# A change to a kernel

A Trainium2 kernel in raw Bass. Each change is traced through the code before it is run; then its result is given, and at the end why.

## The inputs

From the reference program:

~~~python
kernel_name = 'mk_macaron_d1_jaxref_r8_3e8491'
~~~

The reference program's inputs, by name, type and shape:

~~~text
L0_attn_x: float32 [8, 256, 256]
L0_attn_wq_idx: float32 [256, 2048]
L0_attn_wk_idx: float32 [256, 128]
L0_attn_w_iw: float32 [256, 16]
L0_attn_wq: float32 [256, 2048]
L0_attn_wk: float32 [256, 128]
L0_attn_wv: float32 [256, 128]
L0_attn_wo: float32 [2048, 256]
L0_ffn_gate_w: float32 [256, 8]
L0_ffn_w_gate: float32 [8, 256, 176]
L0_ffn_w_up: float32 [8, 256, 176]
L0_ffn_w_down: float32 [8, 176, 256]
L0_ffn_sw_gate: float32 [256, 352]
L0_ffn_sw_up: float32 [256, 352]
L0_ffn_sw_down: float32 [352, 256]
~~~

## The kernel

This version passes the check below. Parts that the changes do not touch are left out, as marked.

~~~python
import numpy as np
import concourse.bass as bass
import concourse.mybir as mybir
from collections import Counter
from contextlib import ExitStack
T = 2048
D = 256
DW = D + 2
NG = 4
GT = 512
NH = 16
NE = 8
HE = 176
NT = 39
NX = 7
BLOCK = 2432
PLACES = ([4608 + BLOCK * e for e in range(8)], [0, 2432, 4864, 8192, 10624, 13056, 16384, 18816])
ROOM = 2176
SPARE = NE * ROOM
CLEAR = 9
CLEARS = -(-(SPARE // 128 + 1) // CLEAR)
BATCHES = (((0, 1), (2, 3)), ((0, 1), (2,), (3,)))
NEG = -1e30
MARK = -3e38
SCALE = float(128) ** -0.5
EPS = 1e-5
TILES = [(b, h, 384 * b + 128 * h, 128 * (h + 1)) for b in range(2) for h in range(2)]
def order():
    def bring(*names):
        return [("bring", q) for q in names]
    def split(eh, el, *names):
        return [("split", q, eh, el) for q in names]
    def high(*names):
        return [("hi", q, "act") for q in names]
    def low(*names):
        return [("lo", q, "dve") for q in names]
    def lifts(*names):
        return [("lift", q) for q in names if q[3]]
    def centre(key, g, at, *engines):
        k = 4 // len(engines)
        return [("centre", key, g, at, eng, k * i, k) for i, eng in enumerate(engines)]
    def part(n, q):
        return ("ex", n, q // 2, q % 2)
    def scatters(n, *groups):
        return [st for r in range(2) for g in groups for st in
                [("tag", n, g)] * r + [("scatter", n, i, r) for i in range(4 * g, 4 * g + 4)]]
    def marks(n, *groups):
        return [("mark", n, g, 0) for g in groups]
    def spread(n, g, r):
        return [("scatter", n, i, r) for i in range(4 * g, 4 * g + 4)]
# ... lines 51 to 80 left out
    def prefetch(n):
        return [("fetch", n, j) for j in range(NX - 1)]
# ... lines 83 to 100 left out
    def fill1(s, late):
        if (s, late) == (1, 0):
            yield ("tables", 0)
        elif (s, late) == (2, 0):
            yield from [("zfill", 0), ("offs", 0, 7)]
        o, p, q = (0, 0, 2, 4, 6, 8, 11, 14, 16, 16)[s:s + 3]
        if late:
            yield from low(*parts[p:min(q, 9)]) + split("act", "dve", *parts[max(p, 9):max(q, 9)])
        else:
            yield from lifts(*parts[o:p])
        if (s, late) == (7, 1):
            yield from prefetch(0)
    yield from shared(0, [0, 2], fill1, 1)
    def fill2(j):
        names = [("sm", 1)] + [("wqi", k) for k in range(4)]
        if j >= 6 and j % 4 == 2:
            i = (j - 6) // 4
            if i and i <= len(names):
                yield from split("pool", "pool", names[i - 1])
            if i < len(names):
                yield from bring(names[i])
    yield from sparse(0, fill2)
    def weigh(name):
        return bring(name) + split("pool", "pool", name)
# ... lines 125 to 172 left out
    def begin_topk(g):
        left.extend((what, g, b, r) for b in range(2) for what, r in [("best", r) for r in range(4)] + [("mask", 0)])
        return [("causal", g, 0), ("causal", g, 1)]
    def drip(k):
        out = left[:k]
        del left[:k]
        return out
    nextq = [0]
    def ahead_to(U):
        while nextq[0] <= min(U, 63):
            yield ("q", nextq[0])
            nextq[0] += 1
# ... lines 185 to 347 left out
    def fill5(s, late):
        if late and s in (1, 2, 3):
            yield from sums[(0, 0, 1, 4, 6)[s]:(0, 1, 4, 6)[s]]
    yield from shared(1, [3], fill5)
    yield from sums[6:]
def buffer(key, g):
    return {"m0": (0, 1, 2, 3), "a": (1, 1, 1, 1), "q": (4, 4, 4, 4), "m1": (1, 5, 0, 6)}[key][g]
def slot(key, g):
    return {"m0": (0, 1, 2, 3), "a": (0, 1, 1, 1), "q": (0, 0, 0, 1), "m1": (4, 5, 0, 1)}[key][g]
def turned(which, g):
    return "q" if which and g in (1, 2) else "a"
def task(st):
    n, g, i = st[1:4]
    return 3 * ((0, 3, 1, 2), (0, 1, 2, 3))[n][g] + i
# ... lines 362 to 420 left out
    def __init__(self, e):
        self.e, self.had = e, {}
    def wait_ge(self, sem, value):
        if value > self.had.get(sem.name, 0):
            self.e.wait_ge(sem, value)
            self.had[sem.name] = value
def macaron_kernel(nc, x, cst_in, row_in, gw_in, wsh_in, wex_in, wqi_in, ws_in, wiw_in, wq_in, wo_in, out):
# ... lines 428 to 432 left out
    ALU = mybir.AluOpType
    ACT = mybir.ActivationFunctionType
    AX = mybir.AxisListType
# ... lines 436 to 438 left out
    with ctx:
        def sb(name, shape, dt=f32, stack=ctx):
            return stack.enter_context(nc.sbuf_tensor(name, shape, dt))
        def dram(name, shape, dt=f32):
            return nc.dram_tensor(name, shape, dt, kind="Internal").ap()
        def carve(arena, o, shape):
            v = arena[:, o:o + int(np.prod(shape))]
            if len(shape) == 2:
                v = v.rearrange("p (a b) -> p a b", b=shape[1])
            elif len(shape) == 3:
                v = v.rearrange("p (a b c) -> p a b c", b=shape[1], c=shape[2])
            return v
        def f(ap):
            return ap.bitcast(f32)
        X = sb("X", [128, 16, D])
        with ExitStack() as fs:
            XN23 = sb("XN23", [128, 2, 4, DW], f32, fs)
        with ExitStack() as fs:
            RAW = sb("RAW", [128, 31232], f32, fs)
        RT = sb("RT", [128, 7168], f32r)
        RR = sb("RR", [128, 24064], f32r)
        R1 = RR[:, 0:21504]
        RAWT, RAWR = RAW[:, 0:7168], RAW[:, 7168:31232]
        stage = sb("stage", [128, 2, 768])
# ... lines 463 to 468 left out
        SEL = sb("SEL", [128, 16, NE], bf16)
        TOT = sb("TOT", [128, 4, NE], bf16)
        XI = sb("XI", [128, 2, 16], u32)
        IDX = sb("IDX", [128, 8], u32)
# ... lines 473 to 475 left out
        PA = sb("PA", [128, 2816])
        ROW = sb("ROW", [128, 120])
        st6 = sb("st", [128, 16, 6])
        mv = sb("mv", [128, 16, 2])
        nt = sb("nt", [128, 16, 4])
        PS = [ctx.enter_context(nc.psum_tensor(f"ps{i}", [128, 512], f32)) for i in range(8)]
        XG = [dram(f"xg{n}", [SPARE + 128, DW]) for n in range(2)]
        YR = [dram(f"yr{n}", [2 * T + 128 * NT, D]) for n in range(2)]
        XN = carve(PA, 0, (4, DW))
        small = {}
        b = 4 * DW
        for name, shape in (("LG", (16, NE)), ("O1", (16, NE)), ("O2", (16, NE)), ("EX", (16, NE)), ("MS", (16, NE)),
                            ("T1", (16, NE)), ("T2", (16, NE)), ("m1", (16,)), ("m2", (16,)), ("k1", (16,)), ("m1x", (16,)),
                            ("ts8", (NE,)), ("NTI", (NE,)), ("NTF", (NE,)), ("BE", (NE,)), ("IB", (NE,)), ("DE", (NE,)),
                            ("ST2", (NE,)), ("OC", (2,)), ("MM", (NE, NE)), ("gw", (2, NE)), ("wiw", (2, NH)),
                            ("upper", (128,))):
            small[name] = carve(PA, b, shape)
            b += int(np.prod(shape))
        OFF, ROWS, CNTR = (PA[0:1, b + 40 * k:b + 40 * k + num].bitcast(i32) for k, num in enumerate((NT, NT, NE)))
        assert b + 88 <= 2816
        LG, O1, O2, EX, MS, T1, T2, m1, m2, k1, m1x, ts8, NTI, NTF, BE, IB, DE, ST2, OC, MM, gw, wiw, upper = small.values()
        less, first, wt = ROW[:, 0:64], ROW[:, 64:72], ROW[:, 72:80]
        steps, pcol, p128 = [ROW[:, 80:88], ROW[:, 88:96]], ROW[:, 96:97], ROW[:, 97:98]
        token = ROW[:, 98:114]
        class Work:
            def __init__(self, FA, RA):
                F = lambda o, *shape: carve(FA, o, shape)
                self.XF = F(1536, DW)
                self.YS = F(5 * DW, 4, D)
                self.back = F(0, 4, D)
                o = 5 * DW + 4 * D
                self.SM, self.TM = F(o, 2, GT), F(o + 1024, 2, GT)
                self.S, self.G = F(o, 2, 176), F(o + 352, 2, 256)
                self.XS = [F(DW * k + (o + 864 - 5 * DW if k > 4 else 0), DW) for k in range(NX)]
                self.GH, self.GL = carve(RA, 0, (3, GT)), carve(RA, 1536, (3, GT))
                self.XTH, self.XTL = carve(RA, 0, (3, D)), carve(RA, 768, (3, D))
                self.GTH, self.GTL = carve(RA, 1536, (2, D)), carve(RA, 2048, (2, D))
        with ExitStack() as fs:
            M0 = Work(sb("FA1", [128, 4362], f32, fs), sb("RA1", [128, 3072], f32r, fs))
        with ExitStack() as fs:
            A = lambda name, shape, dt=f32: sb(name, shape, dt, fs)
            SP = A("SP", [128, 2, 2, 384])
            W = [PA[:, 2048:2816], A("W", [128, 768])]
            PTH = R1[:, 16384:17152].rearrange("p (h n) -> p h n", h=2)
            PTL = R1[:, 17152:17920].rearrange("p (h n) -> p h n", h=2)
            OH, OL = R1[:, 17920:18432], R1[:, 18432:18944]
            QIH = R1[:, 18944:19200].rearrange("p (b n) -> p b n", b=2)
            QIL = R1[:, 19200:19456].rearrange("p (b n) -> p b n", b=2)
            QH = R1[:, 19456:20480].rearrange("p (r b n) -> p r b n", r=4, b=2)
            QL = R1[:, 20480:21504].rearrange("p (r b n) -> p r b n", r=4, b=2)
            QF = A("QF", [128, 4, 2, 128])
            KF = A("KF", [128, 2, 128])
            KH, KL = A("KH", [128, GT], f32r), A("KL", [128, GT], f32r)
            VH, VL = A("VH", [128, 4, 128], f32r), A("VL", [128, 4, 128], f32r)
            M8 = A("M8", [128, 4, 8])
            NB, SM, RC = (A(q, [128, 2, 4]) for q in ("NB", "SM", "RC"))
            R = A("R", [128, 2, 384])
            with ExitStack() as gs:
                KIH, KIL = sb("KIH", [128, GT], f32r, gs), sb("KIL", [128, GT], f32r, gs)
                IW = sb("IW", [128, 4, NH], f32, gs)
            with ExitStack() as gs:
                K2 = sb("K2", [128, 4, DW], f32, gs)
            I, IM = PA[:, 0:768], PA[:, 768:1536]
            KIF, QIF = carve(PA, 1536, (2, 128)), carve(PA, 1792, (2, 128))
        with ExitStack() as fs:
            FA = sb("FA", [128, 4362], f32, fs)
            M1 = Work(FA, sb("RA", [128, 3072], f32r, fs))
        MOE = [M0, M1]
        BLANK = [M0.XF[:, 0:DW], stage[:, 0, 0:DW]]
        IDLE = stage[:, 1, 0:256].bitcast(bf16)
        LT = [stage[0:2 * NE, 0, 0:GT], stage[0:2 * NE, 1, 256:256 + GT]]
        SHELF = [stage[:, 0, :], stage[:, 1, :]]
        NORMED = [XN, xn, XN23[:, 0], XN23[:, 1], carve(stage[:].rearrange("p a b -> p (a b)"), 0, (4, D)),
                  K2, carve(FA, 0, (4, DW))]
        BACK = [[M0.back, XN[:, :, 0:D]], [carve(RAWR, 1024 * k, (4, D)) for k in range(8)]]
        SLOTS = [(xh[:, k], xl[:, k]) for k in range(2)]
        SLOTS += [(carve(a_, o, (2, GT)), carve(a_, o + 1024, (2, GT)))
                  for a_, o in ((RT, 2064), (RT, 4112), (RT, 4608), (RR, 21504))]
        names = ["x0", "x1", "x2", "x3", "ident", "upper", "gw", "iwl", "row", "full0", "full1", *(f"raw{i}" for i in range(19)), "hi_act", "hi_pool", "lifted",
                 "lo_dve", "lo_pool", "ones", "upperb", "blank", "rstd", "xn_dve", "xn_act", "xt", "xh",
                 "ghi", "gates", "warm", "turnable", "gate", "selected", "cnt", "xi", "cntr", "offc", "offp", "off", "shifted", "expd", "raised", "idx",
                 "weights", "marked", *(f"sct{g}" for g in range(4)), "zf",
                 "gu", "gh",
                 "gl", "down", "xres", "tx", "xth", "hid", "sil", "tg", "gth", "sink", "kproj", "kf", "kh", "val",
                 "vr", "vh", "vl", "iwp", "qip", "qif", "qih", "lgp", "relu", "acc", "causal", "bias", "qp", "qf", "qh",
                 "sc", "exp", "rc", "scaled", "pt", "pth", "ov", "oh", "y", "dve", "pool",
                 *(f"bank{k}" for k in range(8)), *(f"xs{k}" for k in range(NX)), *(f"yst{k}" for k in range(4)),
                 *(f"back{k}" for k in range(8)), *(f"gain{g}" for g in range(4)), *(f"out{g}" for g in range(4))]
        S = {q: ctx.enter_context(nc.semaphore(f"s_{q}")) for q in names}
        block = ctx.enter_context(nc.Block())
        def weight(name):
            what, k = name[0], name[-1]
            if what == "sm":
                return ws_in[:, 256 * k:256 * k + 256], 256, (RR[:, 23552:24064] if k == 2 else
                                                              RT[:, 6144 + 512 * k:6656 + 512 * k])
            if what == "sh":
                return wsh_in[k], 768, (RR, RT)[name[1]][:, 1536 * k:1536 * k + 1536]
            if what == "ex":
                _, n, e, p = name
                w, o = (704, 0) if p == 0 else (512, 704)
                a = PLACES[n][e] + 2 * o
                return wex_in[e][:, o:o + w], w, RR[:, a:a + 2 * w]
            if what == "wqi":
                return wqi_in[k], 512, (RR[:, 15360 + 1024 * k:16384 + 1024 * k] if k > 5 else
                                        RT[:, 1024 * k:1024 * k + 1024])
            src, arena = {"wq": (wq_in, R1), "wo": (wo_in, R1[:, 8192:16384])}[what]
            return src[k], 512, arena[:, 1024 * k:1024 * k + 1024]
# ... lines 583 to 591 left out
        def hi_of(name):
            eng, value = upper_of[name]
            return S["hi_" + eng], value
        def lo_of(name):
            eng, value = stored[name]
            return S["lo_" + eng], value
        def span(m, q):
            return slice(4 * BATCHES[m][q][0], 4 * BATCHES[m][q][-1] + 4)
        def fetches(n, j):
            k = j % NX
            return n * len(range(k, NT, NX)) + j // NX + 1
        def stores(n, j):
            k = j % 4
            return n * len(range(k, NT, 4)) + j // 4 + 1
        def back(m, g, r):
            k = 2 * g + r
            return BACK[m][k], k, 1 + m if k < 2 else 1
        def own(name):
            return name[2] if name[0] == "sh" else 3 + 2 * name[2] + name[3]
        def room(name, w):
            if name[0] == "sh":
                o = 1536 * name[2] + 768
                return (RAWR, RAWT)[name[1]][:, o:o + 768]
            if name[0] == "ex":
                _, n, e, p = name
                o = PLACES[n][e] + (1408 if p else 0) + w
                return RAWR[:, o:o + w]
            return SHELF[landed[name][0]][:, 0:w]
        def arrived(name):
            if name[0] in ("sh", "ex"):
                return S[f"raw{own(name)}"], 16 * (name[1] + 1)
            return S[f"full{landed[name][0]}"], 16 * landed[name][1]
        GU = [st for st in stages if st[0] == "gu"]
        TURNS = {}
# ... lines 626 to 628 left out
        LOGITS = {st[1:3]: st for st in stages if st[0] == ("logits" if st[1:2] == (1,) else "unturn")}
        LAST = [[st for st in stages if st[0] == "count" and st[1] == m][-1] for m in range(2)]
        OFFS = [st for st in stages if st[0] == "offs"]
        PLACED = {(st[1], g): at[st].get("place", 0) + 1 for st in stages if st[0] == "place" for g in BATCHES[st[1]][st[2]]}
        CENTRED = {}
# ... lines 634 to 636 left out
        MARKED = {st[1:]: at[st].get("mark", 0) + 1 for st in stages if st[0] == "mark"}
        WEIGHED = {(st[1], g): at[st].get("choose", 0) + 1 for st in stages if st[0] == "choose"
                   for g in BATCHES[st[1]][st[2]]}
        def returned(m, g, r):
            return YR[m][T * r + 512 * g:T * r + 512 * g + 512, :].rearrange("(p t) d -> p t d", t=4)
        def drained(st, bank):
            return S[f"bank{bank}"], at[st].get(("bank", bank), 0) + 1
        def tm_done(c):
            if c < 0:
                return S["bank2"], 0
            return drained(GU[c], 2 + c % 2)
        def x_split(key, g):
            return [drained(*turn) for turn in TURNS[key, g]]
        def x_unread(key, g):
            if key == "m0":
                return S["gu"], 0
            if key == "a":
                return (S["gu"], (6, 24)[g]) if g < 2 else (S["qip"], 16 * g)
            if key == "q":
                return S["qp"], 16 * g
            return ((S["qip"], 64), (S["qip"], 64), (S["qp"], 48), (S["qp"], 64))[g]
        @block.tensor
        def _(e):
            t = Lane(e)
            regs = {}
            def three(o, pairs, first=True, last=True):
                seq = [q for lh, ll, rh, rl in pairs for q in ((lh, rh), (lh, rl), (ll, rh))]
                for i, (a, c) in enumerate(seq):
                    ins = e.matmul(o, a, c, start=first and i == 0, stop=last and i == len(seq) - 1,
                                   skip_group_check=True)
                return ins
            def plain(o, a, c, start=True, stop=True):
                return e.matmul(o, a, c, start=start, stop=stop, skip_group_check=True)
            def split_x(w, o, h, key, g):
                H, L = SLOTS[slot(key, g)]
                return [(w[:, o + 128 * dc:o + 128 * dc + 128], w[:, h + o + 128 * dc:h + o + 128 * dc + 128],
                         H[:, dc, :], L[:, dc, :]) for dc in range(2)]
            def narrow(bank, key, g, w, k):
                H, L = SLOTS[slot(key, g)]
                for i in range(4):
                    o, tok = 2 * k * i, slice(128 * i, 128 * i + 128)
                    for dc in range(2):
                        plain(PS[bank][:, o:o + 2 * k], H[:, dc, tok], w[:, dc, :], dc == 0, False)
                        ins = plain(PS[bank][:, o:o + k], L[:, dc, tok], w[:, dc, 0:k], False, dc == 1)
                return ins
            def products(bank, b, F, H, L, KXF, KXH, KXL):
                o, kb = PS[bank], slice(256 * b, 256 * b + 256)
                plain(o[:, 0:128], F[:, b, :], KXF[:, b, :])
                return three(o[:, 128:384], [(H[:, b, :], L[:, b, :], KXH[:, kb], KXL[:, kb])])
            for st in stages:
                kind, a, n = st[0], st[1:], at[st]
                def free(bank):
                    t.wait_ge(S[f"bank{bank}"], n.get(("bank", bank), 0))
                    t.wait_ge(S["xres"], n.get(("emptied", bank), 0))
# ... lines 691 to 706 left out
                elif kind == "logits" and a[0] == 0:
# ... lines 708 to 710 left out
                    H, L = SLOTS[slot("m0", g)]
# ... lines 712 to 731 left out
                elif kind == "count":
                    m, q, bank = a
                    groups = BATCHES[m][q]
                    o, num = 4 * groups[0], 4 * len(groups)
                    t.wait_ge(S["selected"], n.get("count", 0) + 1)
                    t.wait_ge(S["ones"], 1)
                    t.wait_ge(S["upperb"], 1)
# ... lines 739 to 743 left out
                    for i in range(num if q else 0):
                        plain(PS[bank][:, 8 * i:8 * i + 8], onesb[:], TOT[:, q, :], False, False)
                    plain(PS[bank][:, 8 * num:8 * num + 8], onesb[:], TOT[:, q + 1, :], True, True).then_inc(S["cnt"], 1)
                elif kind == "offs":
                    m, bank = a
                    t.wait_ge(S["offc"], m + 1)
                    free(bank)
                    plain(PS[bank][0:1, 0:NT], OC[0:NT, 0:1], ident[0:NT, 0:NT])
                    plain(PS[bank][0:1, 64:64 + NT], OC[0:NT, 1:2], ident[0:NT, 0:NT]).then_inc(S["offp"], 1)
                elif kind == "gu":
                    m, g, i = a
# ... lines 755 to 763 left out
                elif kind == "down":
# ... lines 765 to 767 left out
                    GH, GL = MOE[m].GH, MOE[m].GL
# ... lines 769 to 778 left out
                elif kind == "turn_x":
                    m, j = a
                    t.wait_ge(S[f"xs{j % NX}"], 16 * fetches(m, j))
                    bank = j % 2
                    free(bank)
# ... lines 784 to 787 left out
                elif kind == "hidden":
# ... lines 789 to 799 left out
                    for dc in range(2):
                        H, L = (v[:, j % 3, 128 * dc:128 * dc + 128] for v in (MOE[m].XTH, MOE[m].XTL))
# ... lines 802 to 814 left out
                elif kind == "sink":
# ... lines 816 to 819 left out
                    H, L = MOE[m].GTH[:, j % 2, :], MOE[m].GTL[:, j % 2, :]
# ... lines 821 to 825 left out
                elif kind == "project":
# ... lines 827 to 832 left out
                    H, L = SLOTS[slot(key, g)]
# ... lines 834 to 854 left out
                elif kind == "iw":
# ... lines 856 to 859 left out
                    free(1)
                    narrow(1, "a", g, wiws, NH).then_inc(S["iwp"], 1)
                elif kind in ("qi", "q"):
                    g, h = a if kind == "qi" else divmod(a[0], 16)
# ... lines 864 to 871 left out
                elif kind == "l":
# ... lines 873 to 878 left out
                    F, H, L = (QF[:, h % 4], QH[:, h % 4], QL[:, h % 4]) if g < 2 else (QIF, QIH, QIL)
# ... lines 880 to 882 left out
                elif kind == "scores":
                    U = a[0]
# ... lines 885 to 894 left out
                elif kind == "flip_p":
                    U = a[0]
# ... lines 897 to 904 left out
                elif kind == "pv":
                    U = a[0]
# ... lines 907 to 917 left out
                elif kind == "wo":
                    U = a[0]
# ... lines 920 to 939 left out
        def _(e):
            t = Lane(e)
            def copy(o, i):
                return e.activation(o, i, ACT.Copy)
            for st in stages:
# ... lines 945 to 956 left out
                elif kind == "gates":
                    t.wait_ge(S["gw"], 16)
                    copy(gws[:, :, 0:NE], gw).then_inc(S["ghi"], 1)
                    t.wait_ge(S["iwl"], 16)
                    copy(wiws[:, :, 0:NH], wiw).then_inc(S["ghi"], 1)
                elif kind == "centre" and a[3] == "act":
                    key, g, o, _, from_, num = a
                    t.wait_ge(S["rstd"], n["moments"])
                    t.wait_ge(S["xt"], n.get(("flipped", buffer(key, g)), 0))
                    if key == "a":
                        t.wait_ge(S["sct1"], 128)
# ... lines 968 to 991 left out
                elif kind == "shift":
                    r = span(*a)
                    t.wait_ge(S["shifted"], n.get("shift", 0) + 1)
                    e.activation(EX[:, r, :], EX[:, r, :], ACT.Exp).then_inc(S["expd"], 1)
                    e.activation(m2[:, r], m2[:, r], ACT.Exp).then_inc(S["raised"], 1)
                elif kind == "tm":
                    m, g, i = a
# ... lines 999 to 1002 left out
                    t.wait_ge(S["idx"], n.get("turn_x", 0))
                    e.activation(MOE[m].SM[:, s % 2, :], PS[s % 2][:, :], ACT.Silu).then_inc(S[f"bank{s % 2}"], 1)
                elif kind == "gh":
                    m, g, i = a
                    s, c = task(st), n.get("gh", 0)
                    t.wait_ge(*tm_done(c))
                    t.wait_ge(S["down"], c - 2)
                    copy(MOE[m].GH[:, s % 3, :], MOE[m].TM[:, s % 2, :]).then_inc(S["gh"], 1)
                elif kind == "turn_x":
                    m, j = a
# ... lines 1013 to 1015 left out
                    if j == 0:
                        t.wait_ge(S["down"], n["down"])
                    copy(MOE[m].XTH[:, j % 3, :], PS[j % 2][:, 0:256]).then_inc(S["xth"], 1)
                elif kind == "hidden":
                    m, j = a
# ... lines 1021 to 1023 left out
                    if j == 0:
                        t.wait_ge(*tm_done(n["tm"] - 1))
                    e.activation(MOE[m].S[:, j % 2, :], PS[2 + j % 2][:, 0:176], ACT.Silu).then_inc(S["sil"], 1)
                elif kind == "turn_g":
                    m, j = a
                    c = NT * m + j
                    t.wait_ge(S["tg"], c + 1)
                    t.wait_ge(S["sink"], c - 1)
                    copy(MOE[m].GTH[:, j % 2, :], PS[4 + j % 2][:, 0:256]).then_inc(S["gth"], 1)
                elif kind == "sink" and a[1] % 2 == 0:
                    m, j = a
                    t.wait_ge(S["sink"], NT * m + j + 1)
                    t.wait_ge(S[f"yst{j % 4}"], 16 * (stores(m, j) - 1))
                    copy(MOE[m].YS[:, j % 4, :], PS[6][:, 0:256]).then_inc(S["bank6"], 1)
                elif kind == "attention":
                    t.wait_ge(S["down"], n["down"])
# ... lines 1040 to 1045 left out
                elif kind == "project":
                    which, g = a
                    c = n.get("project", 0)
                    XF, XH = ((KIF, KIH), (KF, KH))[which]
# ... lines 1050 to 1063 left out
                elif kind in ("qi", "q"):
                    if kind == "qi":
# ... lines 1066 to 1068 left out
                        if g < 2:
                            F, H = QF[:, h % 4], QH[:, h % 4]
                            t.wait_ge(S["lgp"], 2 * (c - 3))
                        else:
                            F, H = QIF, QIH
                            t.wait_ge(S["lgp"], 2 * c)
                    else:
                        c = a[0]
                        h = c % 16
                        F, H = QF[:, h % 4], QH[:, h % 4]
# ... lines 1079 to 1084 left out
                elif kind == "l":
                    c = n.get("l", 0)
                    for b in range(2):
                        t.wait_ge(S["lgp"], 2 * c + b + 1)
                        t.wait_ge(S["acc"], 4 * c - 2 + 2 * b)
                        if b == 0:
                            t.wait_ge(S["vl"], 2 * n.get("values", 0))
                        e.activation(R[:, b, :], PS[1 + b][:, 0:384], ACT.Relu).then_inc(S[f"bank{1 + b}"], 1)
                elif kind == "scores":
                    U = a[0]
# ... lines 1095 to 1103 left out
                elif kind == "flip_p":
                    U = a[0]
# ... lines 1106 to 1109 left out
                elif kind == "pv":
                    U = a[0]
# ... lines 1112 to 1115 left out
        def _(e):
# ... lines 1117 to 1119 left out
            def then(ins):
                own[0] += 1
                ins.then_inc(S["dve"], 1)
                return own[0]
            def after(value):
                t.wait_ge(S["dve"], value)
            def tt(o, p, q, alu):
                return e.tensor_tensor(o, p, q, alu)
            def ts(o, i, p, q, o1, o2=ALU.bypass):
                return e.tensor_scalar(o, i, p, q, o1, o2) if q is not None else e.tensor_scalar(o, i, p, None, o1)
            for st in stages:
                kind, a, n = st[0], st[1:], at[st]
                def x_ready(key, g):
                    if key == "m0":
                        t.wait_ge(S[f"x{g}"], 16)
                    elif key == "a" and g:
                        t.wait_ge(S[f"gain{g}"], 32)
                    else:
                        t.wait_ge(S["xres"], whole[0 if key == "a" else "a", g])
                if kind == "blank" and a[0] == 0:
                    then(e.memset(TOT[:, 0, :], 0.0))
                    e.memset(onesb[:], 1.0).then_inc(S["ones"], 1)
                    t.wait_ge(S["upper"], 16)
                    e.tensor_copy(upperb[:], upper).then_inc(S["upperb"], 1)
                if kind == "blank":
                    m = a[0]
# ... lines 1146 to 1148 left out
                    t.wait_ge(S["row"], 16)
                    ts(BLANK[m][:, D + 1:D + 2], pcol, float(4 * T + 128 * NT), None, ALU.add).then_inc(S["blank"], 1)
                elif kind == "gates":
                    t.wait_ge(S["ghi"], 1)
                    tt(gws[:, :, NE:2 * NE], gw, f(gws[:, :, 0:NE]), ALU.subtract).then_inc(S["gates"], 1)
                    t.wait_ge(S["ghi"], 2)
                    tt(wiws[:, :, NH:2 * NH], wiw, f(wiws[:, :, 0:NH]), ALU.subtract).then_inc(S["gates"], 1)
                elif kind == "stats":
                    key, first_, num, o = a
# ... lines 1158 to 1189 left out
                elif kind == "centre" and a[3] == "dve":
                    key, g, o, _, from_, num = a
                    t.wait_ge(S["rstd"], n["moments"])
                    t.wait_ge(S["xt"], n.get(("flipped", buffer(key, g)), 0))
                    if key == "a":
                        t.wait_ge(S["sct1"], 128)
# ... lines 1196 to 1206 left out
                elif kind in ("flip", "half"):
                    key, g = a[0:2]
                    H, L = SLOTS[slot(key, g)]
# ... lines 1210 to 1212 left out
                elif kind == "unturn" or kind == "logits" and a[0] == 1:
# ... lines 1214 to 1222 left out
                    after(c)
                    tt(LG[:, 4 * g:4 * g + 4, :], LG[:, 4 * g:4 * g + 4, :], two[:, :, 1, :], ALU.add).then_inc(
                        S[f"bank{bank}"], 1)
                elif kind in ("pick", "sel"):
# ... lines 1227 to 1237 left out
                    for src, top, one in ((LG, m1, O1),) if kind == "pick" else ((MS, m2, O2),):
# ... lines 1239 to 1245 left out
                        after(c)
                        c = then(tt(one[:, r, :], T1[:, r, :], across(k1), ALU.is_equal))
                        after(c)
                        if one is O1:
                            c = then(e.scalar_tensor_tensor(MS[:, r, :], O1[:, r, :], MARK, LG[:, r, :],
                                                            ALU.mult, ALU.add))
                            after(c)
                    if kind == "pick":
                        continue
                    c = then(tt(SEL[:, r, :], O1[:, r, :], O2[:, r, :], ALU.add))
                    after(c)
                    c = then(e.tensor_reduce(ts8, SEL[:, r, :].rearrange("p t e -> p e t"), AX.X, ALU.add))
                    after(c)
                    tt(TOT[:, q + 1, :], TOT[:, q, :], ts8, ALU.add).then_inc(S["selected"], 1)
                elif kind == "place":
                    m, q, bank = a
                    groups = BATCHES[m][q]
                    o, num = 4 * groups[0], 4 * len(groups)
                    r = slice(o, o + num)
                    last = q + 1 == len(BATCHES[m])
                    starts = first.rearrange("p (o e) -> p o e", o=1).to_broadcast([128, num, NE])
                    ps = PS[bank]
                    t.wait_ge(S["cnt"], n.get("place", 0) + 1)
# ... lines 1269 to 1290 left out
                    after(c2)
                    e.tensor_copy(XI[:, 1, r], k1[:, r]).then_inc(S["xi"], 1)
                elif kind == "tables":
                    m = a[0]
# ... lines 1295 to 1315 left out
                    after(c)
                    e.tensor_scalar(OC[:, 1:2], k1[:, 0:1], p128, float(SPARE), ALU.add, ALU.min).then_inc(
                        S["offc"], 1)
                elif kind == "offs":
                    m, bank = a
                    t.wait_ge(S["offp"], m + 1)
                    if m:
                        t.wait_ge(S["hid"], NT)
                        t.wait_ge(S[f"xs{38 % NX}"], 16 * fetches(0, 38))
                    ts(OFF, PS[bank][0:1, 0:NT], float(PLACES[m][0]), None, ALU.add).then_inc(S["off"], 1)
                    e.tensor_copy(ROWS, PS[bank][0:1, 64:64 + NT]).then_inc(S[f"bank{bank}"], 1)
                elif kind == "shift":
# ... lines 1328 to 1332 left out
                    after(c)
                    tt(EX[:, r, :], LG[:, r, :], across(m1), ALU.subtract).then_inc(S["shifted"], 1)
                elif kind == "choose":
                    m = a[0]
# ... lines 1337 to 1346 left out
                    after(c)
                    c = then(ts(W2[:, 0, r], k1[:, r], 0.5, None, ALU.mult))
                    after(c)
                    t.wait_ge(S["raised"], n.get("choose", 0) + 1)
                    tt(W2[:, 1, r], W2[:, 0, r], m2[:, r], ALU.mult).then_inc(S["weights"], 1)
                elif kind == "mark":
                    m, g, r = a
                    rows = NORMED[buffer(f"m{m}", g)]
                    t.wait_ge(S["weights"], WEIGHED[m, g])
                    if r:
                        t.wait_ge(S[f"sct{g}"], 128 * m + 64)
                    c = then(e.tensor_copy(rows[:, :, D], W2[:, r, 4 * g:4 * g + 4]))
                    after(c)
                    ts(rows[:, :, D + 1], token[:, 4 * g:4 * g + 4], float(T * r), None, ALU.add).then_inc(S["marked"], 1)
                elif kind == "tm":
                    m, g, i = a
                    s, c = task(st), n.get("tm", 0)
                    bank = 2 + s % 2
                    t.wait_ge(*drained(GU[c], s % 2))
                    t.wait_ge(S["gu"], 2 * c + 2)
                    t.wait_ge(S["gl"], c - 1)
                    tt(MOE[m].TM[:, s % 2, :], MOE[m].SM[:, s % 2, :], PS[bank][:, :], ALU.mult).then_inc(
                        S[f"bank{bank}"], 1)
                elif kind == "gl":
# ... lines 1371 to 1391 left out
                elif kind == "hidden":
# ... lines 1393 to 1397 left out
                    if j == 0:
                        t.wait_ge(*tm_done(n["tm"] - 1))
                    t.wait_ge(S[f"xs{j % NX}"], 16 * fetches(m, j))
                    w = MOE[m].XS[j % NX][:, D:D + 1]
                    both = lambda v: v.rearrange("p (o c) -> p o c", o=1).to_broadcast([128, 2, 64])
# ... lines 1403 to 1413 left out
                elif kind == "sink" and a[1] % 2 == 1:
                    m, j = a
                    t.wait_ge(S["sink"], NT * m + j + 1)
                    t.wait_ge(S[f"yst{j % 4}"], 16 * (stores(m, j) - 1))
                    e.tensor_copy(MOE[m].YS[:, j % 4, :], PS[7][:, 0:256]).then_inc(S["bank7"], 1)
                elif kind == "sum":
                    m, g, r = a[0:3]
# ... lines 1421 to 1423 left out
                    t.wait_ge(S[f"back{k}"], 16 * fill)
                    t.wait_ge(S["xres"], max(wrote.get(4 * g + i, 0) for i in rows))
                    tt(xs, xs, src[:, rows[0]:rows[-1] + 1, :], ALU.add).then_inc(S["xres"], 1)
                    for i in rows:
                        wrote[4 * g + i] = n["xres"] + 1
# ... lines 1429 to 1436 left out
                elif kind == "project":
                    which, g = a
                    c = n.get("project", 0)
                    XH, XL = ((KIH, KIL), (KH, KL))[which]
# ... lines 1441 to 1455 left out
                elif kind == "iw":
# ... lines 1457 to 1460 left out
                    after(c)
                    tt(IW[:], IW[:], two[:, :, 1, :], ALU.add).then_inc(S["bank1"], 1)
                elif kind in ("qi", "q"):
                    if kind == "qi":
                        g, h = a
                        H, L = (QH[:, h % 4], QL[:, h % 4]) if g < 2 else (QIH, QIL)
                        t.wait_ge(S["qih"], 16 * g + h + 1)
                    else:
                        H, L = QH[:, a[0] % 4], QL[:, a[0] % 4]
# ... lines 1470 to 1516 left out
                elif kind == "scores":
                    U = a[0]
# ... lines 1519 to 1532 left out
                elif kind == "scale":
                    U = a[0]
# ... lines 1535 to 1538 left out
                elif kind == "flip_p":
                    U = a[0]
# ... lines 1541 to 1544 left out
                elif kind == "pv":
                    U = a[0]
                    t.wait_ge(S["oh"], U + 1)
                    tt(OL, PS[5][:, :], f(OH), ALU.subtract).then_inc(S["bank5"], 1)
                elif kind == "wo" and a[0] % 16 >= 14:
                    U = a[0]
# ... lines 1551 to 1557 left out
        def _(e):
            t = Lane(e)
            own = [0]
            def then(ins):
                own[0] += 1
                ins.then_inc(S["pool"], 1)
                t.wait_ge(S["pool"], own[0])
            for st in stages:
                kind, a, n = st[0], st[1:], at[st]
                if kind == "warm" and not n.get("warm", 0):
                    e.memset(stage[:, 1, 0:256], 1.0).then_inc(S["warm"], 1)
                elif kind == "split":
                    name, eh, el = a
                    _, w, dst = weight(name)
                    if eh == "pool":
                        t.wait_ge(*arrived(name))
                        if name[0] in ("sm", "wqi"):
                            t.wait_ge(S["gu"], 18 if name in (("sm", 0), ("wqi", 4), ("wqi", 5)) else 12)
                            t.wait_ge(S["sink"], NT if name in (("wqi", 6), ("wqi", 7), ("sm", 2)) else 0)
                            for g in range(4):
                                t.wait_ge(S[f"sct{g}"], 128)
# ... lines 1579 to 1591 left out
                elif kind == "scatter":
# ... lines 1593 to 1599 left out
                    t.wait_ge(S["marked"], MARKED.get((m, g, r), 0))
                    e.indirect_dma_start(
                        out=XG[m], out_offset=bass.IndirectOffsetOnAxis(ap=XI[:, r, i:i + 1], axis=0),
                        in_=NORMED[buffer(f"m{m}", g)][:, i % 4, :], in_offset=None).then_inc(S[f"sct{g}"], 16)
                elif kind == "turn_x":
                    m, j = a
                    t.wait_ge(S[f"xs{j % NX}"], 16 * fetches(m, j))
                    if j >= 8:
                        t.wait_ge(S[f"yst{j % 4}"], 16 * stores(m, j - 8))
                    e.tensor_scalar(IDX[:, j % 8:j % 8 + 1], pcol, float(2 * T + 128 * j), MOE[m].XS[j % NX][:, D + 1:DW],
                                    ALU.add, ALU.min).then_inc(S["idx"], 1)
                elif kind == "sink":
                    m, j = a
                    t.wait_ge(S["idx"], NT * m + j + 1)
                    t.wait_ge(*drained(st, 6 + j % 2))
                    e.indirect_dma_start(
                        out=YR[m], out_offset=bass.IndirectOffsetOnAxis(ap=IDX[:, j % 8:j % 8 + 1], axis=0),
                        in_=MOE[m].YS[:, j % 4, :], in_offset=None).then_inc(S[f"yst{j % 4}"], 16)
                elif kind == "gain":
                    m, g, r = a
# ... lines 1620 to 1639 left out
                elif kind == "scale":
                    U = a[0]
# ... lines 1642 to 1650 left out
        def _(e):
# ... lines 1652 to 1661 left out
            for st in stages:
# ... lines 1663 to 1677 left out
                elif kind == "clear":
                    t.wait_ge(S["blank"], 2)
                    k, num = a[0], min(CLEAR, SPARE // 128 + 1 - CLEAR * a[0])
                    rows = XG[1][128 * CLEAR * k:128 * (CLEAR * k + num), :].rearrange("(k p) d -> p k d", p=128)
                    e.dma_start(rows, BLANK[1].rearrange("p (o d) -> p o d", o=1).to_broadcast([128, num, DW])).then_inc(
                        S["zf"], 16)
                elif kind == "zfill":
# ... lines 1685 to 1692 left out
                elif kind == "fetch":
# ... lines 1694 to 1698 left out
                    if j >= NX:
                        t.wait_ge(S["tx"], NT * m + j - NX + 1)
                        t.wait_ge(S["idx"], NT * m + j - NX + 1)
                        t.wait_ge(*drained(("hidden", m, j - NX), 2 + (j - NX) % 2))
                    elif j > 4:
                        t.wait_ge(S["gl"], n["gl"])
                    row = e.value_load(ROWS[0:1, j:j + 1], min_val=0, max_val=SPARE)
                    e.dma_start(MOE[m].XS[j % NX], XG[m][bass.ds(row, 128), :]).then_inc(S[f"xs{j % NX}"], 16)
                elif kind == "read":
                    m, g, r = a
# ... lines 1709 to 1723 left out
def kernel(**inputs):
# ... lines 1725 to 1729 left out
    def halves(w):
        return w.reshape(2, 128, w.shape[1]).transpose(1, 0, 2)
    def shared(w):
        w = _np.concatenate([w, _np.zeros((D, 32), w.dtype)], axis=1)
        return halves(w).reshape(128, 2, 3, 128).transpose(2, 0, 1, 3).reshape(3, 128, 256)
    down = _np.concatenate([a["ffn_sw_down"], _np.zeros((32, D), a["ffn_sw_down"].dtype)], axis=0).reshape(3, 128, D)
    wsh = _np.concatenate([shared(a["ffn_sw_gate"]), shared(a["ffn_sw_up"]), down], axis=2)
    def by_pairs(w):
        return halves(w).reshape(128, 2, 8, 2, 128).transpose(2, 0, 3, 1, 4).reshape(8, 128, 512)
# ... lines 1739 to 1765 left out
    for name in arrays:
        arrays[name] = _np.ascontiguousarray(arrays[name])
        args.append(nc.dram_tensor(name, arrays[name].shape, _mybir.dt.from_np(arrays[name].dtype),
                                   kind="ExternalInput").ap())
    args.append(nc.dram_tensor("out_0", (T, D), _mybir.dt.float32, kind="ExternalOutput").ap())
# ... lines 1771 to 1774 left out
~~~

## The check

Each version is built for the chip and then run in the instruction-level simulator with its race detector on. The run must end, and the outputs must be finite and agree with the reference within bounds. A version can fail by a data race, a semaphore race, a deadlock, NaN or inf, wrong values, a read of memory that it has not written, or a refusal by the build. The simulator fills memory that was never written with NaN and refuses most reads of bytes that still belong to an earlier tile.

## Change 1, to the kernel above

~~~diff
--- before.py
+++ after.py
@@ -5,7 +5,7 @@
 from contextlib import ExitStack
 T = 2048
 D = 256
-DW = D + 2
+DW = 272
 NG = 4
 GT = 512
 NH = 16
@@ -486,14 +486,14 @@
         b = 4 * DW
         for name, shape in (("LG", (16, NE)), ("O1", (16, NE)), ("O2", (16, NE)), ("EX", (16, NE)), ("MS", (16, NE)),
                             ("T1", (16, NE)), ("T2", (16, NE)), ("m1", (16,)), ("m2", (16,)), ("k1", (16,)), ("m1x", (16,)),
-                            ("ts8", (NE,)), ("NTI", (NE,)), ("NTF", (NE,)), ("BE", (NE,)), ("IB", (NE,)), ("DE", (NE,)),
+                            ("NTI", (NE,)), ("NTF", (NE,)), ("BE", (NE,)), ("IB", (NE,)), ("DE", (NE,)),
                             ("ST2", (NE,)), ("OC", (2,)), ("MM", (NE, NE)), ("gw", (2, NE)), ("wiw", (2, NH)),
                             ("upper", (128,))):
             small[name] = carve(PA, b, shape)
             b += int(np.prod(shape))
         OFF, ROWS, CNTR = (PA[0:1, b + 40 * k:b + 40 * k + num].bitcast(i32) for k, num in enumerate((NT, NT, NE)))
         assert b + 88 <= 2816
-        LG, O1, O2, EX, MS, T1, T2, m1, m2, k1, m1x, ts8, NTI, NTF, BE, IB, DE, ST2, OC, MM, gw, wiw, upper = small.values()
+        LG, O1, O2, EX, MS, T1, T2, m1, m2, k1, m1x, NTI, NTF, BE, IB, DE, ST2, OC, MM, gw, wiw, upper = small.values()
         less, first, wt = ROW[:, 0:64], ROW[:, 64:72], ROW[:, 72:80]
         steps, pcol, p128 = [ROW[:, 80:88], ROW[:, 88:96]], ROW[:, 96:97], ROW[:, 97:98]
         token = ROW[:, 98:114]
@@ -511,7 +511,7 @@
                 self.XTH, self.XTL = carve(RA, 0, (3, D)), carve(RA, 768, (3, D))
                 self.GTH, self.GTL = carve(RA, 1536, (2, D)), carve(RA, 2048, (2, D))
         with ExitStack() as fs:
-            M0 = Work(sb("FA1", [128, 4362], f32, fs), sb("RA1", [128, 3072], f32r, fs))
+            M0 = Work(sb("FA1", [128, 5 * DW + 3072], f32, fs), sb("RA1", [128, 3072], f32r, fs))
         with ExitStack() as fs:
             A = lambda name, shape, dt=f32: sb(name, shape, dt, fs)
             SP = A("SP", [128, 2, 2, 384])
@@ -527,18 +527,18 @@
             KF = A("KF", [128, 2, 128])
             KH, KL = A("KH", [128, GT], f32r), A("KL", [128, GT], f32r)
             VH, VL = A("VH", [128, 4, 128], f32r), A("VL", [128, 4, 128], f32r)
-            M8 = A("M8", [128, 4, 8])
+            M8 = carve(stage[:, 1, :], 576, (4, 8))
             NB, SM, RC = (A(q, [128, 2, 4]) for q in ("NB", "SM", "RC"))
             R = A("R", [128, 2, 384])
             with ExitStack() as gs:
                 KIH, KIL = sb("KIH", [128, GT], f32r, gs), sb("KIL", [128, GT], f32r, gs)
-                IW = sb("IW", [128, 4, NH], f32, gs)
+                IW = carve(stage[:, 1, :], 512, (4, NH))
             with ExitStack() as gs:
                 K2 = sb("K2", [128, 4, DW], f32, gs)
             I, IM = PA[:, 0:768], PA[:, 768:1536]
             KIF, QIF = carve(PA, 1536, (2, 128)), carve(PA, 1792, (2, 128))
         with ExitStack() as fs:
-            FA = sb("FA", [128, 4362], f32, fs)
+            FA = sb("FA", [128, 5 * DW + 3072], f32, fs)
             M1 = Work(FA, sb("RA", [128, 3072], f32r, fs))
         MOE = [M0, M1]
         BLANK = [M0.XF[:, 0:DW], stage[:, 0, 0:DW]]
@@ -550,7 +550,7 @@
         BACK = [[M0.back, XN[:, :, 0:D]], [carve(RAWR, 1024 * k, (4, D)) for k in range(8)]]
         SLOTS = [(xh[:, k], xl[:, k]) for k in range(2)]
         SLOTS += [(carve(a_, o, (2, GT)), carve(a_, o + 1024, (2, GT)))
-                  for a_, o in ((RT, 2064), (RT, 4112), (RT, 4608), (RR, 21504))]
+                  for a_, o in ((RT, 8 * DW), (RT, 8 * DW + 2048), (RT, 4608), (RR, 21504))]
         names = ["x0", "x1", "x2", "x3", "ident", "upper", "gw", "iwl", "row", "full0", "full1", *(f"raw{i}" for i in range(19)), "hi_act", "hi_pool", "lifted",
                  "lo_dve", "lo_pool", "ones", "upperb", "blank", "rstd", "xn_dve", "xn_act", "xt", "xh",
                  "ghi", "gates", "warm", "turnable", "gate", "selected", "cnt", "xi", "cntr", "offc", "offp", "off", "shifted", "expd", "raised", "idx",
@@ -1254,9 +1254,9 @@
                         continue
                     c = then(tt(SEL[:, r, :], O1[:, r, :], O2[:, r, :], ALU.add))
                     after(c)
-                    c = then(e.tensor_reduce(ts8, SEL[:, r, :].rearrange("p t e -> p e t"), AX.X, ALU.add))
+                    c = then(e.tensor_reduce(T1[:, o, :], SEL[:, r, :].rearrange("p t e -> p e t"), AX.X, ALU.add))
                     after(c)
-                    tt(TOT[:, q + 1, :], TOT[:, q, :], ts8, ALU.add).then_inc(S["selected"], 1)
+                    tt(TOT[:, q + 1, :], TOT[:, q, :], T1[:, o, :], ALU.add).then_inc(S["selected"], 1)
                 elif kind == "place":
                     m, q, bank = a
                     groups = BATCHES[m][q]
@@ -1355,6 +1355,8 @@
                     t.wait_ge(S["weights"], WEIGHED[m, g])
                     if r:
                         t.wait_ge(S[f"sct{g}"], 128 * m + 64)
+                    if buffer(f"m{m}", g) > 3 and r == 0:
+                        then(e.memset(rows[:, :, D + 2:DW], 0.0))
                     c = then(e.tensor_copy(rows[:, :, D], W2[:, r, 4 * g:4 * g + 4]))
                     after(c)
                     ts(rows[:, :, D + 1], token[:, 4 * g:4 * g + 4], float(T * r), None, ALU.add).then_inc(S["marked"], 1)
@@ -1566,6 +1568,8 @@
                 kind, a, n = st[0], st[1:], at[st]
                 if kind == "warm" and not n.get("warm", 0):
                     e.memset(stage[:, 1, 0:256], 1.0).then_inc(S["warm"], 1)
+                    for k in range(4):
+                        then(e.memset(NORMED[k][:, :, D + 2:DW], 0.0))
                 elif kind == "split":
                     name, eh, el = a
                     _, w, dst = weight(name)
@@ -1606,7 +1610,7 @@
                     t.wait_ge(S[f"xs{j % NX}"], 16 * fetches(m, j))
                     if j >= 8:
                         t.wait_ge(S[f"yst{j % 4}"], 16 * stores(m, j - 8))
-                    e.tensor_scalar(IDX[:, j % 8:j % 8 + 1], pcol, float(2 * T + 128 * j), MOE[m].XS[j % NX][:, D + 1:DW],
+                    e.tensor_scalar(IDX[:, j % 8:j % 8 + 1], pcol, float(2 * T + 128 * j), MOE[m].XS[j % NX][:, D + 1:D + 2],
                                     ALU.add, ALU.min).then_inc(S["idx"], 1)
                 elif kind == "sink":
                     m, j = a
~~~

### Trace

1. The diff, hunk by hunk.
- `DW` goes from 258 to 272. It touches `XN23`, `XN`, `K2`, `XG`, `XF`, `XS`, `YS`, `BLANK`, `NORMED` and the offsets of the small tables in `PA`.
- `ts8` leaves the small tables; `T1[:, o, :]` takes its place in "sel".
- `FA1` and `FA` become `5 * DW + 3072` = 4432 columns (before: 4362).
- `M8` becomes `stage[:, 1, 576:608]` and `IW` becomes `stage[:, 1, 512:576]`.
- `SLOTS` 2 and 3 start at `8 * DW` = 2176 and 4224 of `RT`.
- "mark" gains a VectorE memset of columns 258:272 for buffers above 3, counted on `dve`.
- "warm" gains four GpSimd memsets of columns 258:272 of `NORMED[0..3]`, counted on `pool`.
- "turn_x" on GpSimd reads `XS[...][:, D + 1:D + 2]`.

2. Layout of `PA`. Before, the tables total 7×128 + 4×16 + 7×8 + 2 + 64 + 16 + 32 + 128 = 1258, so `b` = 1032 + 1258 = 2290. After, they total 1250 and `b` = 1088 + 1250 = 2338. `assert b + 88 <= 2816` holds at 2426.
Does a table that was clear of `W[0] = PA[:, 2048:2816]` now fall inside it? Before, `m1x` sat at 1976:1992, `BE` ended at 2024 and `ST2` at 2048. After, `T2` ends at 1984, `m1x` is 2032:2048 and `NTI` starts at 2048. So `NTI` to `ST2` newly alias `W[0]`, as `OC`, `MM`, `gw`, `wiw`, `upper` and `OFF` already did. Their writers and the users of `W` are left out.

3. `Work`. `o` = 1360 + 1024 = 2384; `SM` is 2384:3408 and `TM` is 3408:4432, ending on the new size. `XS[5]` starts at 1360 + (2384 + 864 − 1360) = 3248, where `G` ends (2736 + 512). `XS[6]` is 3520:3792, in range. `XF` is 1536:1808, inside `YS` (1360:2384). `carve(FA, 0, (4, DW))` is 0:1088. All indices fit.

4. `SLOTS`. `XN23` is the first scoped tensor after `X`, 2×4×272 = 2176 columns. The old constant 2064 equals 8×258, and the new start 2176 equals 8×272, so the start follows the size of `XN23`. Slot 2 is 2176:4224 and slot 3 is 4224:6272.
Does slot 3 newly overlap a weight? `weight(("sm", 0))` is `RT[:, 6144:6656]`. The old slot ended at 6160 and already overlapped it by 16 columns. The wait that separates them is `t.wait_ge(S["gu"], 18 if name in (("sm", 0), ...` in the GpSimd "split". That wait is on the count of "gu" matmuls, not on columns, so it covers the wider overlap 6144:6272 too.

5. SBUF total. `xn`, `xh` and `xl` are declared in lines left out, so the total cannot be formed. `FA` and `FA1` each grow by 280 bytes and `K2` by 224. `M8` releases 128 bytes and `IW` 256. A refusal for space is not shown.

6. `T1[:, o, :]` in "sel". The last earlier reader of `T1` is `tt(one[:, r, :], T1[:, r, :], across(k1), ALU.is_equal)`, followed by `after(c)`. The reduce is followed by `after(c)` before the add reads it. The shape is [128, 8], as for `ts8`, and an fp32 SBUF output is legal for VectorE. The add increments `selected`, not `dve`; the next writer of `T1` and the binding of `o` in this branch are left out.

7. GpSimd read in "turn_x". `D + 1:DW` was 257:258, and `D + 1:D + 2` is the same single column. It stays a [128, 1] pointer scalar behind the `xs` wait.

8. Pad columns of `NORMED`, read by `in_=NORMED[...][:, i % 4, :]` over all 272 columns.
For "m0" the buffers are 0, 1, 2, 3. Each memset passes through `then`, which ends in `t.wait_ge(S["pool"], own[0])`. The scatter issues later from the same GpSimd stream, so the pads have landed.
For "m1" the buffers are 1, 5, 0, 6.
- g = 1 (`K2`) and g = 3 (`FA`): the memset increments `dve` to c − 1, the copy to c, and `after(c)` precedes the op that raises `marked`. The scatter waits on `MARKED`.
- g = 0 (`xn`): its declaration is left out.
- g = 2 (`XN = PA[:, 0:1088]`): its pads are overwritten by `I` and `IM` during attention. They hold written data, though not zeros. `MARK` and `NEG` are finite constants.

9. `BLANK`. `BLANK[0] = M0.XF[:, 0:DW]` and `BLANK[1] = stage[:, 0, 0:DW]` are now 272 wide, and "clear" broadcasts `[128, num, DW]`. Only the write of column 257 is printed. The fill in lines 1146 to 1148 is left out, so coverage of 258:272 is not settled here.

10. `IW` and `M8` in `stage[:, 1, 512:608]`. Who else holds these bytes?
- `SHELF[1] = stage[:, 1, :]`; `room` returns `SHELF[...][:, 0:w]`. For the names that use the shelf, `weight` gives w = 256 ("sm") or 512 ("wqi", "wq", "wo"). "sh" and "ex" land in `RAWR` or `RAWT`. Columns 0:512 stop exactly at `IW`.
- `IDLE` is 0:256, clear of both.
- `NORMED[4]` is the flattened `stage` 0:1024, which is `stage[:, 0, :]` plus `stage[:, 1, 0:256]`, clear of both.
- `LT[1] = stage[0:16, 1, 256:768]` overlaps both on partitions 0 to 15.

11. Is `LT[1]` live during attention? `LOGITS` pairs m = 0 with "unturn" and m = 1 with "logits". For m = 1 the printed VectorE branch adds `two[:, :, 1, :]` into `LG`, and no printed line names `LT` after its definition. The first writes of `IW` ("iw") and `M8` come in attention. `IW` follows the `iwp` matmul on key "a". That key's `x_ready` waits on `xres` or `gain{g}`, and its centre waits on `sct1` ≥ 128. The scatters wait on `marked`, which waits on `weights`, downstream of the m = 0 logits. So the m = 0 routing, to which "unturn" belongs, is ordered ahead of the first write by a semaphore chain. The lines that read and write `LT` are left out.

12. Semaphore counts. `pool` gains 4 and `dve` gains 2, both through `own[0]`, which every printed wait takes its value from. `warm` and `marked` keep their counts. GpSimd memset into SBUF is legal. No new wait depends on another engine, so no cycle arises. Does an early write precede the pad memsets on those bytes? `XN` pads end at 1088, below `LG`. `XN23` pads lie below 2176. The printed writers of rows touch columns 256 and 257 only.

13. Weighing. No printed line yields a certain fault. The open points, in order of risk:
- the width of the `BLANK` fill and the shape of `xn` (unwritten read or shape refusal);
- the total SBUF space;
- the new alias of `NTI` to `ST2` with `W[0]`;
- `LT[1]` against `IW` and `M8`.

The riskiest new access is the write of `IW` into `stage[:, 1, 512:576]`. It is closed against the shelf by `SHELF[landed[name][0]][:, 0:w]` with w ≤ 512, and against the m = 0 routing by the `sct1` and `xres` waits. The forecast is a pass, with moderate confidence.

Verdict before the run: it passes the check (chance of passing: 62 in 100).

### Result

The version passed the check. It also gave the right result on a Trainium2 chip.

## Why change 1 passed

A near version read memory that it had not written, or went out of bounds:

~~~text
RuntimeError: Attempt to read data for sbuf tensor PA (id: 25) accessed memory that's partially uninitialized
~~~

From that version to this one:

~~~diff
--- before.py
+++ after.py
@@ -1356,4 +1356,6 @@
                     if r:
                         t.wait_ge(S[f"sct{g}"], 128 * m + 64)
+                    if buffer(f"m{m}", g) > 3 and r == 0:
+                        then(e.memset(rows[:, :, D + 2:DW], 0.0))
                     c = then(e.tensor_copy(rows[:, :, D], W2[:, r, 4 * g:4 * g + 4]))
                     after(c)
@@ -1567,4 +1569,6 @@
                 if kind == "warm" and not n.get("warm", 0):
                     e.memset(stage[:, 1, 0:256], 1.0).then_inc(S["warm"], 1)
+                    for k in range(4):
+                        then(e.memset(NORMED[k][:, :, D + 2:DW], 0.0))
                 elif kind == "split":
                     name, eh, el = a
~~~

With `DW = 272` the scatter reads whole rows, `in_=NORMED[buffer(f"m{m}", g)][:, i % 4, :]`, 272 columns each. "mark" writes only columns 256 and 257 beyond the normalised data, so columns 258:272 need a writer of their own. The deciding rule is the check's: a DMA's read of SBUF bytes never written is refused.

`for k in range(4): then(e.memset(NORMED[k][:, :, D + 2:DW], 0.0))` covers buffers 0 to 3, all of "m0". Its `then` ends in `t.wait_ge(S["pool"], own[0])`, so the writes have completed before GpSimd issues a later scatter. The memset in "mark" covers buffers 5 and 6 (`K2`, `FA`) for "m1". `after(c)` waits for a `dve` count that includes it before `marked` is raised.

The near version lacks both memsets. Its message names `PA`, and `NORMED[0] = XN = carve(PA, 0, (4, DW))`, with pads at 258:272, 530:544, 802:816 and 1074:1088. The failing read is likely the first scatter from `XN`; the message does not name the instruction. That run shows the GpSimd memset is needed. No run lacking only the "mark" memset is shown, and no chip run of the near version. No printed line computes on the pad columns.

The trace in hindsight. Step 8 decided it: it tied the 272-column scatter to both memsets and their waits, though step 13 ranked `IW` as the riskiest access.

Step 8's "its pads are overwritten by `I` and `IM`" is not shown false. `I` is `PA[:, 0:768]` and `IM` is `PA[:, 768:1536]`, so all four pads lie inside them. Their writers are not printed, so whether every pad column is rewritten stays open; the GpSimd memset has written the pads either way.

Steps 2, 5, 6, 8 (for `xn`), 9 and 11 rested on left-out lines. The result settles their doubts for this run: the `BLANK` fill, the shape of `xn`, SBUF space, the next writer of `T1` and the binding of `o`, the alias of `NTI` to `ST2` with `W[0]`, and `LT[1]` against `IW` and `M8`.

To carry over. When a row that a DMA moves whole is widened by padding, list every buffer the DMA can read and find, for each, the write of the new columns and the wait that puts it before the first DMA.
